# A change to a kernel

A Trainium2 kernel in raw Bass. Each change is traced through the code before it is run; then its result is given, and at the end why.

## The inputs

From the reference program:

~~~python
kernel_name = 'mk_adaln_ffn_d2_seqx_r4_bd91c2'
~~~

The reference program's inputs, by name, type and shape:

~~~text
x: float32 [128, 64, 1024]
cond_128: float32 [128, 128]
fside_S_0: float32 [64]
L0_cond_W0: float32 [128, 128]
L0_cond_b0: float32 [128]
L0_cond_W1: float32 [128, 128]
L0_cond_b1: float32 [128]
L0_cond_W2: float32 [128, 8]
L0_cond_b2: float32 [8]
L0_cond_weight: float32 [8, 64, 64, 1]
L0_cond_bias_k: float32 [8, 64]
L0_ffn_W_base: float32 [1024, 1024]
L0_ffn_b_base: float32 [1024]
L0_ffn_W_gate: float32 [8, 1024]
L0_ffn_W_thr: float32 [1, 1024]
L0_ffn_b_thr: float32 [1]
L0_ffn_A: float32 [8, 16, 1024]
L0_ffn_B: float32 [8, 1024, 16]
L1_cond_weight: float32 [64, 16, 9]
L1_cond_c_weight: float32 [64, 128]
L1_ffn_gate_w: float32 [8, 1024]
L1_ffn_base_w: float32 [1024, 1024]
L1_ffn_base_b: float32 [1024]
L1_ffn_lora_A: float32 [8, 16, 1024]
L1_ffn_lora_B: float32 [8, 1024, 16]
~~~

## The kernel

This version passes the check below. Parts that the changes do not touch are left out, as marked.

~~~python
import concourse.bass as bass
from concourse import mybir
from contextlib import ExitStack
F32 = mybir.dt.float32
F32R = mybir.dt.float32r
U32 = mybir.dt.uint32
ALU = mybir.AluOpType
ACT = mybir.ActivationFunctionType
AX = mybir.AxisListType
P = 128
C = 64
H = 1024
KT = H // P
HB = 512
E_, R_ = 8, 16
ER = E_ * R_
NAG = (ER + E_ + 2, ER + E_)
G, GC = 4, 16
TAPS, REACH = 9, 4
BR = 8
Q = H // BR
EIGHTHS = ((0, 3), (3, 6), (6, 8))
BANK0 = tuple(a * H // BR for a, _ in EIGHTHS)
UP_EIGHTHS = (0, 1, 2, 6, 3, 4, 5, 7)
BANKN = tuple((b - a) * H // BR for a, b in EIGHTHS)
NW = H + NAG[0]
BG = P // GC
HALF_B = BG // 2
SHIFT_ROWS = ((0, 112), (112, P - 1))
SHIFTS = 2 * 16 * len(SHIFT_ROWS)
MODES = 8
MIX_AFTER = (0, 1, 2, 3)
MIX_AFTER_FIRST = (1, 3, 4, 5)
TURN_AFTER, UP_AFTER = 4, 5
PIECES = 4
NC = 4
CH = H // NC
def bcast(ap, axis, n):
    v = ap.unsqueeze(axis)
    shape = list(v.shape)
    shape[axis] = n
    return v.broadcast_to(shape)
def build(nc, x, condw, condr, mixw, l0w, l0b, l0B, convw, l1w, l1b, l1B, out):
    NT = x.shape[0]
    STEPS = NT // P
    x1 = nc.dram_tensor("x1_scratch", [NT, H], F32).ap()
    rows = nc.dram_tensor("row_scratch", [2, STEPS, P], F32).ap()
    atts = nc.dram_tensor("att_scratch", [2, STEPS, MODES], F32).ap()
    with ExitStack() as ctx:
        def sb(name, shape, dt=F32):
            return ctx.enter_context(nc.sbuf_tensor(name, shape, dt))
        def sem(name):
            return ctx.enter_context(nc.semaphore(name))
        stage = sb("stage", [P, KT, NW])
        Whi, Wlo = sb("Whi", [P, KT, NW], F32R), sb("Wlo", [P, KT, NW], F32R)
        Bhi, Blo = sb("Bhi", [P, 2, H], F32R), sb("Blo", [P, 2, H], F32R)
        CT = sb("CT", [P, G, 2, 2, P], F32R)
        shifted = sb("shifted", [P, 2, BR, HALF_B * GC])
        bias = sb("bias", [P, H])
        Xraw = sb("Xraw", [P, 2, H])
        Xhi, Xlo = sb("Xhi", [P, H], F32R), sb("Xlo", [P, H], F32R)
        Y = sb("Y", [P, H])
        Yhi, Ylo = sb("Yhi", [P, 2, H], F32R), sb("Ylo", [P, 2, H], F32R)
        res = sb("res", [P, 2, H])
        outb = sb("outb", [P, 2, H])
# ... lines 66 to 71 left out
        M = sb("M", [P, 2, P], F32R)
# ... lines 73 to 85 left out
        psB = ctx.enter_context(nc.psum_tensor("psB", [P, 6, HB], F32))
        psT = ctx.enter_context(nc.psum_tensor("psT", [P, 2, HB], F32))
        psG, psW = psB[:, 0, :], psB[:, 1, :]
        def turned(par):
            return psB[:, 3 * par + 2, BANKN[2]:BANKN[2] + P]
# ... lines 91 to 108 left out
        b0_in, bias_in = sem("b0_in"), sem("bias_in")
        w_in = [sem(f"w_in{k}") for k in range(KT)]
        l1s_in, conv_zero, conv_in = sem("l1s_in"), sem("conv_zero"), sem("conv_in")
        ident_zero, consts = sem("ident_zero"), sem("consts")
        mm_cond, act_cond, dve_cond = sem("mm_cond"), sem("act_cond"), sem("dve_cond")
        cond_out, att_in = sem("cond_out"), sem("att_in")
        w_hi, w_lo, w_loP = sem("w_hi"), sem("w_lo"), sem("w_loP")
        s_hi, s_lo, s_loP = sem("s_hi"), sem("s_lo"), sem("s_loP")
        base_tile = sem("base_tile")
        x_loaded = [sem(f"x_loaded{p}") for p in range(2)]
        g_loaded = [sem(f"g_loaded{p}") for p in range(2)]
        r_loaded = [sem(f"r_loaded{p}") for p in range(2)]
        row_loaded = [sem(f"row_loaded{p}") for p in range(2)]
        stored = [sem(f"stored{p}") for p in range(2)]
        side_zero, side_out, side_in, y_sum = sem("side_zero"), sem("side_out"), sem("side_in"), sem("y_sum")
        x_hi, x_lo = sem("x_hi"), sem("x_lo")
        prod_ready, agg_ready, m_hi, m_lo = sem("prod_ready"), sem("agg_ready"), sem("m_hi"), sem("m_lo")
        mixed, y_part, y_chunk, yhi_half, ylo_half = sem("mixed"), sem("y_part"), sem("y_chunk"), sem("yhi_half"), sem("ylo_half")
        base_done, ag_copied = sem("base_done"), sem("ag_copied")
        nmax_ready, exp_ready, gate0 = sem("nmax_ready"), sem("exp_ready"), sem("gate0")
        m8_ready, diff_ready, exp2_ready, gate1 = sem("m8_ready"), sem("diff_ready"), sem("exp2_ready"), sem("gate1")
        hw_ready, tr_done, ht_hi, ht_lo = sem("hw_ready"), sem("tr_done"), sem("ht_hi"), sem("ht_lo")
        wts_ready, up_done = sem("wts_ready"), sem("up_done")
        res_ready, rest_added, o_done = sem("res_ready"), sem("rest_added"), sem("o_done")
        def as_f32(ap):
            return ap.bitcast(F32)
        def y_half(ap, layer, h):
            if layer == 0:
                return ap[:, h * HB:(h + 1) * HB]
            return ap.rearrange("p (t n) -> p t n", t=BR)[:, :, h * HALF_B * GC:(h + 1) * HALF_B * GC]
        def run(eng, step):
            def layer(n):
                return n // STEPS if 0 <= n < 2 * STEPS else None
            def peeled(n):
                step(n // 2, n % 2, *(layer(n + d) for d in (-1, 0, 1, 2)))
            for lay in range(2):
                first = lay * STEPS
                peeled(first)
                peeled(first + 1)
                with eng.Fori(first // 2 + 1, (first + STEPS) // 2 - 1) as j:
                    step(j, 0, lay, lay, lay, lay)
                    step(j, 1, lay, lay, lay, lay)
                peeled(first + STEPS - 2)
                peeled(first + STEPS - 1)
        def before(j, par):
            return (j, 0) if par else (j - 1, 1)
        def after(j, par):
            return (j + 1, 0) if par else (j, 1)
        block = ctx.enter_context(nc.Block())
        @block.sync
        def _(sp):
            def load_x(j, par, layer):
                n = 2 * j + par
                if layer == 0:
                    sp.dma_start(Xraw[:, par, 0:H], x[bass.ds(n * P, P), :]).then_inc(x_loaded[par], 16)
                else:
                    dst = Xraw[:, par, :].rearrange("p (b q) -> p b q", b=BG)
                    m = n - STEPS
                    src = x1[bass.ds(m * P, P), :].rearrange("(b i) (r q) -> r i b q", b=BG, r=BR)
                    for r in range(BR):
                        sp.dma_start(dst[r * GC:(r + 1) * GC, :, :], src[r]).then_inc(g_loaded[par], 16)
                sp.dma_start(row[:, par, :], rows[layer, bass.ds(n - layer * STEPS, 1), :].rearrange("a t -> (a t)")
                             .partition_broadcast(P)).then_inc(row_loaded[par], 16)
            sp.dma_start(conds, condw).then_inc(cond_in, 16)
            sp.dma_start(Xraw[:, 0, 0:H], x[0:P, :]).then_inc(x_loaded[0], 16)
            def load_w(ks):
                for k in ks:
                    sp.dma_start(stage[:, k, 0:NW - 1], l0w[k * P:(k + 1) * P, :]).then_inc(w_in[k], 16)
            load_w(range(0, 1))
            sp.wait_ge(dve_cond, 4)
# ... lines 179 to 191 left out
            load_w(range(3, 5))
            sp.dma_start(Xraw[:, 1, 0:H], x[P:2 * P, :]).then_inc(x_loaded[1], 16)
            load_w(range(5, KT))
            sp.dma_start(b0raw, l0B).then_inc(b0_in, 16)
            sp.dma_start(bias[:, :], l0b.partition_broadcast(P)).then_inc(bias_in, 16)
            def step(j, par, lay0, lay, lay1, lay2):
                n = 2 * j + par
                if lay2 is not None:
                    sp.wait_ge(x_hi, n + 1)
                    sp.wait_ge(x_lo, n + 1)
                    if lay == 0:
                        sp.wait_ge(res_ready, n + 1)
                    sp.wait_ge(y_chunk, NC * n + NC)
                    if lay2 == 1:
                        sp.wait_ge(stored[par], 16 * (j - STEPS // 2 + 2))
                    load_x(j + 1, par, lay2)
                if lay == 0 and isinstance(j, int) and n == 0:
                    sp.wait_ge(w_hi, KT)
                    sp.wait_ge(w_lo, KT // 2)
                    sp.wait_ge(w_loP, KT // 2)
                    sp.dma_start(b1raw, l1B).then_inc(l1s_in, 16)
                    sp.wait_ge(conv_zero, 1)
                    for r in range(BR):
                        to = craw[r * GC:(r + 1) * GC, :, :, :].rearrange("p g w (t o) -> p g w t o", o=GC)
                        t0, t1 = max(0, r - REACH), min(BR, r + REACH + 1)
                        u0 = t0 + REACH - r
                        sp.dma_start(to[:, :, 0, t0:t1, :], convw[:, :, u0:u0 + t1 - t0, :]).then_inc(conv_in, 16)
                        if r < REACH:
                            t0, t1, u0 = r + REACH, BR, 0
                        else:
                            t0, t1, u0 = 0, r - REACH + 1, BR + REACH - r
                        sp.dma_start(to[:, :, 1, t0:t1, :], convw[:, :, u0:u0 + t1 - t0, :]).then_inc(conv_in, 16)
                if isinstance(j, int) and n == STEPS - 1:
                    sp.dma_start(bias[:, :], l1b.partition_broadcast(P)).then_inc(bias_in, 16)
                if lay1 == 1:
                    for h in range(2):
                        shift(*after(j, par), h)
                if lay0 is not None:
                    store(*before(j, par), lay0)
                if isinstance(j, int) and n in (1, STEPS - 2):
                    if n > 1:
                        sp.wait_ge(s_hi, 3)
                        sp.wait_ge(s_loP, 2)
                    for k in range(0, KT // 2) if n == 1 else range(KT // 2, KT):
                        sp.dma_start(stage[:, k, 0:H + NAG[1]], l1w.rearrange("(p k) n -> p k n", p=P)[:, k, :])\
                            .then_inc(w_in[k], 16)
                if lay1 == 1:
                    sp.dma_start(res[:, 1 - par, :], x1[bass.ds((n + 1 - STEPS) * P, P), :])\
                        .then_inc(r_loaded[1 - par], 16)
            def shift(j, par, h):
                m = 2 * j + par - STEPS
                sp.wait_ge(side_out, NC * m + 2 * h + 2)
                if isinstance(m, int) and m == 0:
                    sp.wait_ge(side_zero, 1)
                else:
                    sp.wait_ge(y_sum, 2 * m + h - 1)
                for p0, p1 in SHIFT_ROWS:
                    sp.dma_start(shifted[p0 + 1:p1 + 1, h, 0:REACH, :], side[p0:p1, h, 0:REACH, :])\
                        .then_inc(side_in, 16)
                    sp.dma_start(shifted[p0:p1, h, REACH:BR, :], side[p0 + 1:p1 + 1, h, REACH:BR, :])\
                        .then_inc(side_in, 16)
            def store(j, par, layer):
                n = 2 * j + par
                sp.wait_ge(o_done, n + 1)
                to = x1 if layer == 0 else out
                sp.dma_start(to[bass.ds((n - layer * STEPS) * P, P), :], outb[:, par, :]).then_inc(stored[par], 16)
            run(sp, step)
            store(STEPS - 1, 1, 1)
            for par in range(2):
                sp.wait_ge(stored[par], 16 * STEPS)
        @block.gpsimd
        def _(pool):
            pool.memset(ident[:, :], 0.0).then_inc(ident_zero, 1)
            pool.wait_ge(ident_zero, 1)
            pool.affine_select(out=ident[:, :], in_=ident[:, :], compare_op=ALU.not_equal, fill=1.0, base=0,
                               pattern=[[-1, P]], channel_multiplier=1).then_inc(consts, 1)
            for e in range(E_):
                last = pool.memset(iota[:, e:e + 1], float(e))
            last.then_inc(consts, 1)
            pool.memset(as_f32(M[:, :, :]), 0.0)
            pool.memset(stage[:, :, NW - 1:NW], 0.0).then_inc(consts, 1)
            pool.memset(shifted[:, :, :, :], 0.0).then_inc(side_zero, 1)
            def split_lo(k, layer):
                pool.wait_ge(w_hi, KT * layer + k + 1)
                w = H + NAG[layer]
                pool.tensor_tensor(Wlo[:, k, 0:w], stage[:, k, 0:w], as_f32(Whi[:, k, 0:w]), ALU.subtract)\
                    .then_inc(w_loP, 1)
            def low_x(j, par, layer):
                n = 2 * j + par
                w = H // PIECES
                pool.wait_ge(x_hi, n + 1)
                for i in range(PIECES):
                    piece = slice(i * w, (i + 1) * w)
                    last = pool.tensor_tensor(Xlo[:, piece], Xraw[:, par, piece], as_f32(Xhi[:, piece]), ALU.subtract)
                last.then_inc(x_lo, 1)
# ... lines 287 to 313 left out
            residual(0, 0, 0)
            def step(j, par, lay0, lay, lay1, lay2):
                n = 2 * j + par
                if isinstance(j, int) and n == 0:
                    pool.wait_ge(w_hi, KT)
                    pool.wait_ge(w_lo, KT // 2)
                    pool.wait_ge(w_loP, KT // 2)
                    pool.memset(craw, 0.0).then_inc(conv_zero, 1)
                if isinstance(j, int) and n == STEPS - 1:
                    for k in range(1, KT - 2, 2):
                        split_lo(k, 1)
                if lay2 is not None:
                    low_x(j + 1, par, lay2)
                if isinstance(j, int) and n == STEPS - 1:
                    split_lo(KT - 1, 1)
                if lay1 is not None:
                    residual(*after(j, par), lay1)
                if isinstance(j, int) and n == 1:
                    pool.wait_ge(s_hi, 2)
                    pool.tensor_tensor(Blo[:, 1, :], b1raw, as_f32(Bhi[:, 1, :]), ALU.subtract).then_inc(s_loP, 1)
                    pool.wait_ge(s_hi, 3)
                    pool.tensor_tensor(CT[:, :, 1, :, :], craw, as_f32(CT[:, :, 0, :, :]), ALU.subtract)\
                        .then_inc(s_loP, 1)
            run(pool, step)
        @block.scalar
        def _(act):
            act.dma_start(condrs, condr.partition_broadcast(P)).then_inc(condr_in, 16)
            for a in range(2):
                act.dma_start(mixT[a * C:(a + 1) * C, :, :], mixw).then_inc(mix_in, 16)
            def high_x(j, par, layer):
                n = 2 * j + par
                if layer == 0:
                    act.wait_ge(x_loaded[par], 16 * (j + 1))
                else:
                    act.wait_ge(g_loaded[par], 16 * BR * (j - STEPS // 2 + 1))
                if not (isinstance(n, int) and n == 0):
                    act.wait_ge(mixed, NC * n)
                nc.scalar.copy(Xhi[:, :], Xraw[:, par, :]).then_inc(x_hi, 1)
            def high_m(n):
                act.wait_ge(agg_ready, n + 1)
                nc.scalar.copy(M[0:C, 0, 0:C], agg[0:C, :])
                nc.scalar.copy(M[C:P, 0, C:P], agg[C:P, :]).then_inc(m_hi, 1)
            def split_y(j, par, layer, halves):
                n = 2 * j + par
                if 0 in halves and not (isinstance(j, int) and j == 0):
                    act.wait_ge(base_done, n - 1)
                for h in halves:
                    if layer == 0:
                        act.wait_ge(y_chunk, NC * n + 2 * h + 2)
                    else:
                        act.wait_ge(y_sum, 2 * (n - STEPS) + h + 1)
                    nc.scalar.copy(y_half(Yhi[:, par, :], layer, h), y_half(Y[:, :], layer, h)).then_inc(yhi_half, 1)
            def copy_side(j, par, c):
                m = 2 * j + par - STEPS
                act.wait_ge(y_chunk, NC * (m + STEPS) + c + 1)
                if isinstance(m, int) and m == 0:
                    act.wait_ge(agg_ready, STEPS)
                else:
                    act.wait_ge(side_in, SHIFTS * (2 * m + c // 2 - 1))
                bank = psT[:, c % 2, :].rearrange("p (b s t o) -> p b s t o", b=2, s=2, t=BR)
                to = side[:, c // 2, :, :].rearrange("p t (b o) -> p b t o", b=HALF_B)
                b = 2 * (c % 2)
                nc.scalar.copy(to[:, b:b + 2], bank[:, :, 1]).then_inc(side_out, 1)
            def split_w(k, layer):
                act.wait_ge(w_in[k], 16 * (layer + 1))
                if layer:
                    if k < KT - 1:
                        act.wait_ge(base_tile, k + 1)
                    else:
                        act.wait_ge(base_done, STEPS)
                w = H + NAG[layer]
                nc.scalar.copy(Whi[:, k, 0:w], stage[:, k, 0:w]).then_inc(w_hi, 1)
            act.wait_ge(mm_cond, 1)
            nc.scalar.activation(h0, psG[:, 0:P], ACT.Gelu, bias=b0s).then_inc(act_cond, 1)
            act.wait_ge(mm_cond, 3)
            nc.scalar.activation(h1, psW[:, 0:P], ACT.Gelu, bias=b1s).then_inc(act_cond, 1)
            high_x(0, 0, 0)
            act.wait_ge(dve_cond, 2)
            for a in range(2):
                nc.scalar.activation(ex[:, a, :], lg[:, a, :], ACT.Exp, bias=nmx2[:, a:a + 1],
                                     accum_out=sum2[:, a:a + 1]).then_inc(act_cond, 1)
            act.wait_ge(consts, 3)
            for k in range(2):
                split_w(k, 0)
            high_m(0)
            for k in range(2, KT // 2):
                split_w(k, 0)
            split_y(0, 0, 0, range(2))
            high_x(0, 1, 0)
            high_m(1)
            for k in range(KT // 2, KT):
                split_w(k, 0)
            act.wait_ge(b0_in, 16)
            nc.scalar.copy(Bhi[:, 0, :], b0raw).then_inc(s_hi, 1)
            def step(j, par, lay0, lay, lay1, lay2):
                n = 2 * j + par
                last_of_0 = isinstance(j, int) and n == STEPS - 1
                if lay0 is not None:
                    weigh(*before(j, par), lay0)
                for c in range(NC):
                    if last_of_0:
                        split_w(c, 1)
                    if lay1 == 1:
                        copy_side(*after(j, par), c)
                if lay1 is not None:
                    split_y(*after(j, par), lay1, range(0, 1))
                if lay1 == 1 and lay0 is not None:
                    high_ht(*before(j, par))
                if lay2 is not None and not last_of_0:
                    high_x(j + 1, par, lay2)
                if lay1 != 1 and lay0 is not None:
                    high_ht(*before(j, par))
                if lay1 is not None:
                    split_y(*after(j, par), lay1, range(1, 2))
                if lay2 == 0:
                    high_m(n + 2)
                if last_of_0:
                    for k in range(KT // 2, KT - 2):
                        split_w(k, 1)
                    high_x(j + 1, par, lay2)
                if isinstance(j, int) and n == 1:
                    act.wait_ge(l1s_in, 16)
                    nc.scalar.copy(Bhi[:, 1, :], b1raw).then_inc(s_hi, 1)
                    act.wait_ge(conv_in, 16 * 2 * BR)
                    nc.scalar.copy(CT[:, :, 0, :, :], craw).then_inc(s_hi, 1)
                if isinstance(j, int) and n == STEPS - 1:
                    for k in range(KT - 2, KT):
                        split_w(k, 1)
            def weigh(j, par, layer):
                n = 2 * j + par
                if layer == 0:
                    act.wait_ge(nmax_ready, n + 1)
                    nc.scalar.activation(eg, ag[:, ER:ER + E_], ACT.Exp, bias=nmax, accum_out=den[:, 0:1])
                    nc.scalar.activation(texp, ag[:, ER + E_:ER + E_ + 1], ACT.Exp, bias=nbthr, scale=-1.0)\
                        .then_inc(exp_ready, 1)
                else:
                    act.wait_ge(diff_ready, n - STEPS + 1)
                    nc.scalar.activation(e2, diff, ACT.Exp).then_inc(exp2_ready, 1)
            def high_ht(j, par):
                n = 2 * j + par
                act.wait_ge(tr_done, n + 1)
                nc.scalar.copy(HThi[:, :], turned(par)).then_inc(ht_hi, 1)
            run(act, step)
# ... lines 457 to 459 left out
        def _(dve):
            def mixing_matrix(n):
                nc.vector.tensor_tensor(prod, mixT, bcast(attv(n), 2, C), ALU.mult)\
                    .then_inc(prod_ready, 1)
                dve.wait_ge(prod_ready, n + 1)
                if not (isinstance(n, int) and n == 0):
                    dve.wait_ge(m_hi, n)
                nc.vector.tensor_reduce(agg[:, :], prod.rearrange("p k o -> p o k"), AX.X, ALU.add)\
                    .then_inc(agg_ready, 1)
            def low_m(n):
                dve.wait_ge(agg_ready, n + 1)
                dve.wait_ge(m_hi, n + 1)
                nc.vector.tensor_tensor(M[0:C, 1, 0:C], agg[0:C, :], as_f32(M[0:C, 0, 0:C]), ALU.subtract)
                nc.vector.tensor_tensor(M[C:P, 1, C:P], agg[C:P, :], as_f32(M[C:P, 0, C:P]), ALU.subtract)\
                    .then_inc(m_lo, 1)
            def attv(n):
                if isinstance(n, int):
                    return attb[:, n, :]
                return attb[:, bass.ds(n, 1), :].rearrange("p a k -> p (a k)")
            def evacuate_y(j, par, layer, chunks):
                n = 2 * j + par
                if 0 in chunks:
                    dve.wait_ge(row_loaded[par], 16 * (j + 1))
                for c in chunks:
                    h = c // 2
                    dve.wait_ge(mixed, NC * n + c + 1)
                    if not (isinstance(n, int) and n == 0):
                        dve.wait_ge(yhi_half, 2 * n + (h - 1 if layer == 0 else 0))
                    if layer == 0:
                        bank = psT[:, c % 2, :].rearrange("p (b s n) -> p b s n", b=2, s=2)
                        y = Y[:, c * CH:(c + 1) * CH].rearrange("p (b n) -> p b n", b=2)
                        nc.vector.tensor_tensor(y, bank[:, :, 0, :], bcast(row[:, par, :], 1, 2), ALU.add).then_inc(y_part, 1)
                        dve.wait_ge(y_part, NC * n + c + 1)
                        nc.vector.tensor_tensor(y, bank[:, :, 1, :], y, ALU.add).then_inc(y_chunk, 1)
                    else:
                        bank = psT[:, c % 2, :].rearrange("p (b s t o) -> p b s t o", b=2, s=2, t=BR)
                        y = Y[:, :].rearrange("p (t b o) -> p b t o", t=BR, b=BG)[:, 2 * c:2 * c + 2]
                        add = bcast(row[:, par, c * 2 * GC:(c + 1) * 2 * GC].rearrange("p (b o) -> p b o", b=2), 2, BR)
                        nc.vector.tensor_tensor(y, bank[:, :, 0], add, ALU.add).then_inc(y_chunk, 1)
            def add_shifted(j, par, h):
                m = 2 * j + par - STEPS
                dve.wait_ge(side_in, SHIFTS * (2 * m + h + 1))
                dve.wait_ge(y_chunk, NC * (m + STEPS) + 2 * h + 2)
                y = y_half(Y[:, :], 1, h)
                nc.vector.tensor_tensor(y, shifted[:, h, :, :], y, ALU.add).then_inc(y_sum, 1)
            def split_y(j, par, layer, halves):
                n = 2 * j + par
                for h in halves:
                    dve.wait_ge(yhi_half, 2 * n + h + 1)
                    nc.vector.tensor_tensor(y_half(Ylo[:, par, :], layer, h), y_half(Y[:, :], layer, h),
                                            as_f32(y_half(Yhi[:, par, :], layer, h)), ALU.subtract).then_inc(ylo_half, 1)
            def split_w(k, layer):
                dve.wait_ge(w_hi, KT * layer + k + 1)
                w = H + NAG[layer]
                nc.vector.tensor_tensor(Wlo[:, k, 0:w], stage[:, k, 0:w], as_f32(Whi[:, k, 0:w]), ALU.subtract)\
                    .then_inc(w_lo, 1)
            def add_rest(j, par):
                n = 2 * j + par
                r0, r1 = EIGHTHS[2]
                rest = res[:, par, r0 * Q:r1 * Q]
                dve.wait_ge(res_ready, n + 1)
                nc.vector.tensor_tensor(rest, psB[:, 3 * par + 2, 0:BANKN[2]], rest, ALU.add).then_inc(rest_added, 1)
            def emit(j, par, layer):
                n = 2 * j + par
                dve.wait_ge(up_done, n + 1)
                dve.wait_ge(rest_added, n + 1)
                if not (isinstance(j, int) and j == 0):
                    dve.wait_ge(stored[par], 16 * j)
                to = outb[:, par, :].rearrange("p (r q) -> p r q" if layer == 0 else "p (q r) -> p r q", r=BR)
                for b, (r0, r1) in enumerate(EIGHTHS):
                    if b < 2:
                        product = psB[:, 3 * par + b, 0:BANKN[b]].rearrange("p (r q) -> p r q", q=Q)
                    else:
                        product = psB[:, 3 * par:3 * par + 2, BANKN[0]:HB]
                    last = nc.vector.tensor_tensor(
                        to[:, r0:r1, :], product,
                        res[:, par, :].rearrange("p (r q) -> p r q", r=BR)[:, r0:r1, :], ALU.add)
                last.then_inc(o_done, 1)
            dve.wait_ge(condr_in, 16)
# ... lines 539 to 555 left out
            nc.vector.tensor_tensor(crow.rearrange("p (a o) -> p a o", a=2),
                                    psT[0:STEPS, 0, 0:P].rearrange("p (a o) -> p a o", a=2),
                                    bcast(cbs, 1, 2), ALU.add).then_inc(dve_cond, 1)
            nc.vector.tensor_scalar(nbthr, bthrs, -1.0, None, ALU.mult).then_inc(dve_cond, 1)
            dve.wait_ge(att_in, 32)
            dve.wait_ge(mix_in, 32)
# ... lines 562 to 592 left out
            def gates1(j, par, logits):
# ... lines 594 to 601 left out
                dve.wait_ge(exp2_ready, n + 1)
                nc.vector.tensor_scalar(s2, e2, 1.0, None, ALU.add).then_inc(gate1, 1)
                dve.wait_ge(gate1, g + 3)
                nc.vector.reciprocal(r2, s2).then_inc(gate1, 1)
# ... lines 606 to 611 left out
            def weigh(j, par, layer):
                n = 2 * j + par
                w = NAG[layer]
                bank = psB[:, 3 * par + 2, BANKN[2]:BANKN[2] + w]
                dve.wait_ge(base_done, n + 1)
                nc.vector.tensor_copy(ag[:, 0:w], bank).then_inc(ag_copied, 1)
                (gates0 if layer == 0 else gates1)(j, par, bank[:, ER:ER + E_]).then_inc(wts_ready, 1)
                dve.wait_ge(wts_ready, n + 1)
                dve.wait_ge(ag_copied, n + 1)
                if not (isinstance(n, int) and n == 0):
                    dve.wait_ge(tr_done, n)
                nc.vector.tensor_tensor(hw[:, :].rearrange("p (e r) -> p e r", e=E_),
                                        ag[:, 0:ER].rearrange("p (e r) -> p e r", e=E_),
                                        bcast(wts, 2, R_), ALU.mult).then_inc(hw_ready, 1)
            def low_ht(j, par):
                n = 2 * j + par
                dve.wait_ge(ht_hi, n + 1)
                nc.vector.tensor_tensor(HTlo[:, :], turned(par), as_f32(HThi[:, :]), ALU.subtract).then_inc(ht_lo, 1)
            def step(j, par, lay0, lay, lay1, lay2):
                n = 2 * j + par
                last_of_0 = isinstance(j, int) and n == STEPS - 1
                if lay0 is not None:
                    weigh(*before(j, par), lay0)
                if isinstance(j, int) and n == STEPS:
                    split_w(KT - 2, 1)
                if lay1 is not None:
                    evacuate_y(*after(j, par), lay1, range(0, 1))
                if last_of_0:
                    split_w(0, 1)
                if lay1 is not None:
                    evacuate_y(*after(j, par), lay1, range(1, 2))
                if lay2 == 0:
                    mixing_matrix(n + 2)
                if lay1 is not None:
                    evacuate_y(*after(j, par), lay1, range(2, 3))
                if last_of_0:
                    split_w(2, 1)
                if lay1 == 0:
                    split_y(*after(j, par), lay1, range(0, 1))
                if lay1 == 1:
                    add_shifted(*after(j, par), 0)
                if lay1 is not None:
                    evacuate_y(*after(j, par), lay1, range(3, NC))
                if lay1 == 1:
                    split_y(*after(j, par), lay1, range(0, 1))
                if lay0 is not None:
                    low_ht(*before(j, par))
                    add_rest(*before(j, par))
                if lay1 == 0:
                    split_y(*after(j, par), lay1, range(1, 2))
                if lay1 == 1:
                    add_shifted(*after(j, par), 1)
                if lay2 == 0:
                    low_m(n + 2)
                if last_of_0:
                    split_w(4, 1)
                if lay0 is not None:
                    emit(*before(j, par), lay0)
                if lay1 == 1:
                    split_y(*after(j, par), lay1, range(1, 2))
            run(dve, step)
            weigh(STEPS - 1, 1, 1)
            low_ht(STEPS - 1, 1)
            add_rest(STEPS - 1, 1)
            emit(STEPS - 1, 1, 1)
        @block.tensor
        def _(pe):
            mm = nc.tensor.matmul
            def mix(j, par, layer, c):
                n = 2 * j + par
                if c == 0:
                    pe.wait_ge(x_hi, n + 1)
                    pe.wait_ge(x_lo, n + 1)
                    if layer == 0:
                        pe.wait_ge(m_hi, n + 1)
                        pe.wait_ge(m_lo, n + 1)
                    elif isinstance(j, int) and n == STEPS:
                        pe.wait_ge(s_hi, 3)
                        pe.wait_ge(s_loP, 2)
                if layer == 1 and not (isinstance(j, int) and n == STEPS and c < 2):
                    pe.wait_ge(side_out, NC * (n - STEPS) + c - 1)
                elif not (isinstance(n, int) and n == 0 and c < 2):
                    pe.wait_ge(y_chunk, NC * n + c - 1)
                for t in range(2):
                    to = psT[:, c % 2, t * 2 * P:(t + 1) * 2 * P]
                    k = 2 * c + t
                    xs = slice(k * P, (k + 1) * P)
                    if layer == 0:
                        mm(to, Xhi[:, xs], M[:, :, :].rearrange("p s n -> p (s n)"), start=True, stop=False)
                        last = mm(to[:, 0:P], Xlo[:, xs], M[:, 0, :], start=False, stop=True)
                    else:
                        hi, lo = (CT[:, k % G, s, :, :].rearrange("p w n -> p (w n)") for s in range(2))
                        mm(to, Xhi[:, xs], hi, start=True, stop=False)
                        mm(to, Xhi[:, xs], lo, start=False, stop=False)
                        last = mm(to, Xlo[:, xs], hi, start=False, stop=True)
                last.then_inc(mixed, 1)
            def base(j, par, layer, k):
                n = 2 * j + par
                if layer == 0 and k % (KT // 2) == 0:
                    pe.wait_ge(yhi_half, 2 * n + 1 + 2 * k // KT)
                    pe.wait_ge(ylo_half, 2 * n + 1 + 2 * k // KT)
                if layer == 1 and k == 0:
                    pe.wait_ge(yhi_half, 2 * n + 2)
                    pe.wait_ge(ylo_half, 2 * n + 2)
                if k == 0 and not (isinstance(j, int) and j == 0):
                    pe.wait_ge(o_done, n - 1)
                if isinstance(j, int) and n in (0, STEPS):
                    pe.wait_ge(w_hi, KT * layer + k + 1)
                    pe.wait_ge(w_loP if k % 2 else w_lo, KT // 2 * layer + k // 2 + 1)
                yh, yl = Yhi[:, par, k * P:(k + 1) * P], Ylo[:, par, k * P:(k + 1) * P]
                for y, w in ((yh, Whi), (yh, Wlo), (yl, Whi)):
                    for b in range(3):
                        cols = BANKN[b] + (NAG[layer] if b == 2 else 0)
                        last = mm(psB[:, 3 * par + b, 0:cols], y, w[:, k, BANK0[b]:BANK0[b] + cols],
                                  start=(k == 0 and y is yh and w is Whi), stop=(k == KT - 1 and y is yl))
                if isinstance(j, int) and n == STEPS - 1 and k < KT - 1:
                    last.then_inc(base_tile, 1)
                if k == KT - 1:
                    last.then_inc(base_done, 1)
            def turn(j, par):
                n = 2 * j + par
                pe.wait_ge(hw_ready, n + 1)
                if isinstance(n, int) and n == 0:
                    pe.wait_ge(consts, 1)
                mm(turned(par), hw[:, :], ident[:, :], start=True, stop=True, is_transpose=True).then_inc(tr_done, 1)
            def up(j, par, layer):
                n = 2 * j + par
                if isinstance(n, int) and n == 0:
                    pe.wait_ge(s_hi, 1)
                    pe.wait_ge(s_lo, 1)
                pe.wait_ge(ht_hi, n + 1)
                pe.wait_ge(ht_lo, n + 1)
                for y, w in ((HThi, Bhi), (HThi, Blo), (HTlo, Bhi)):
                    for b in range(2):
                        last = mm(psB[:, 3 * par + b, :], y[:, :], w[:, layer, b * HB:(b + 1) * HB],
                                  start=False, stop=(y is HTlo), skip_group_check=True)
                last.then_inc(up_done, 1)
            pe.wait_ge(cond_in, 16)
            mm(psG[:, 0:P], w0s, emb, start=True, stop=True).then_inc(mm_cond, 1)
            for a in range(2):
                last = mm(psT[0:STEPS, 0, a * C:(a + 1) * C], emb[:, a * STEPS:(a + 1) * STEPS], cws,
                          start=True, stop=True)
            last.then_inc(mm_cond, 1)
            pe.wait_ge(act_cond, 1)
            mm(psW[:, 0:P], w1s, h0, start=True, stop=True).then_inc(mm_cond, 1)
            pe.wait_ge(act_cond, 2)
            for a in range(2):
                last = mm(psG[0:STEPS, 128 + a * E_:128 + (a + 1) * E_], h1[:, a * STEPS:(a + 1) * STEPS], w2s,
                          start=True, stop=True)
            last.then_inc(mm_cond, 1)
            pe.wait_ge(dve_cond, 6)
            pe.wait_ge(consts, 3)
            for c in range(NC):
                mix(0, 0, 0, c)
            def step(j, par, lay0, lay, lay1, lay2):
                mix_after = MIX_AFTER_FIRST if isinstance(j, int) and j == 0 and par == 0 else MIX_AFTER
                for k in range(KT):
                    base(j, par, lay, k)
                    if k == TURN_AFTER and lay0 is not None:
                        turn(*before(j, par))
                    if k in mix_after and lay1 is not None:
                        mix(*after(j, par), lay1, mix_after.index(k))
                    if k == UP_AFTER and lay0 is not None:
                        up(*before(j, par), lay0)
            run(pe, step)
            turn(STEPS - 1, 1)
            up(STEPS - 1, 1, 1)
_OUT = ((128, 64, 1024), "float32")
def kernel(**inputs):
    import numpy as np
    import concourse.bacc as bacc
    from concourse.bass_utils import run_bass_kernel_spmd
    a = {k: np.asarray(v) for k, v in inputs.items()}
    def rq(w):
        return w.reshape(*w.shape[:-1], Q, BR).swapaxes(-1, -2).reshape(w.shape)
    def up(w):
        return rq(w).reshape(ER, BR, Q)[:, UP_EIGHTHS, :].reshape(ER, H)
# ... lines 789 to 807 left out
    for name, v in arrays.items():
        v = np.ascontiguousarray(v)
        feeds[f"in_{name}"] = v
        args.append(nc.dram_tensor(f"in_{name}", v.shape, mybir.dt.from_np(v.dtype), kind="ExternalInput").ap())
    out = nc.dram_tensor("out", (a["x"].shape[0] * C, H), F32, kind="ExternalOutput").ap()
# ... lines 813 to 816 left out
~~~

## The check

Each version is built for the chip and then run in the instruction-level simulator with its race detector on. The run must end, and the outputs must be finite and agree with the reference within bounds. A version can fail by a data race, a semaphore race, a deadlock, NaN or inf, wrong values, a read of memory that it has not written, or a refusal by the build. The simulator fills memory that was never written with NaN and refuses most reads of bytes that still belong to an earlier tile. The race detector takes semaphore waits and drains, with what follows from them, as order. Queue order serves between TensorE's matmuls and transposes, except in the row-tile case below; on another engine it does not order a compute instruction's write after an earlier compute instruction's read, whatever the distance. It also counts as data races, when nothing orders them, two engines on one PSUM bank and 32-partition quadrant, reads included; two matmuls from different row tiles of one tiling mode into one bank and quadrant; and two Pool instructions in which different Q7 cores both read or both write the same 16 partitions, the cores being counted from each operand's start partition. A wait on an engine's compute instruction covers its earlier compute instructions. Most reads of SBUF or PSUM bytes last written under another tensor's name are refused, padding included.

## Change 1, to the kernel above

~~~diff
--- before.py
+++ after.py
@@ -30,8 +30,9 @@
 SHIFTS = 2 * 16 * len(SHIFT_ROWS)
 MODES = 8
 MIX_AFTER = (0, 1, 2, 3)
+CONV_AFTER = (0, 0, 1, 1)
 MIX_AFTER_FIRST = (1, 3, 4, 5)
-TURN_AFTER, UP_AFTER = 4, 5
+TURN_AFTER, UP_AFTER = (4, 2), (5, 3)
 PIECES = 4
 NC = 4
 CH = H // NC
@@ -44,6 +45,7 @@
     NT = x.shape[0]
     STEPS = NT // P
     x1 = nc.dram_tensor("x1_scratch", [NT, H], F32).ap()
+    x1b = nc.dram_tensor("x1_block_scratch", [NT, H], F32).ap()
     rows = nc.dram_tensor("row_scratch", [2, STEPS, P], F32).ap()
     atts = nc.dram_tensor("att_scratch", [2, STEPS, MODES], F32).ap()
     with ExitStack() as ctx:
@@ -120,6 +122,7 @@
         r_loaded = [sem(f"r_loaded{p}") for p in range(2)]
         row_loaded = [sem(f"row_loaded{p}") for p in range(2)]
         stored = [sem(f"stored{p}") for p in range(2)]
+        blocked = [sem(f"blocked{p}") for p in range(2)]
         side_zero, side_out, side_in, y_sum = sem("side_zero"), sem("side_out"), sem("side_in"), sem("y_sum")
         x_hi, x_lo = sem("x_hi"), sem("x_lo")
         prod_ready, agg_ready, m_hi, m_lo = sem("prod_ready"), sem("agg_ready"), sem("m_hi"), sem("m_lo")
@@ -162,11 +165,7 @@
                 if layer == 0:
                     sp.dma_start(Xraw[:, par, 0:H], x[bass.ds(n * P, P), :]).then_inc(x_loaded[par], 16)
                 else:
-                    dst = Xraw[:, par, :].rearrange("p (b q) -> p b q", b=BG)
-                    m = n - STEPS
-                    src = x1[bass.ds(m * P, P), :].rearrange("(b i) (r q) -> r i b q", b=BG, r=BR)
-                    for r in range(BR):
-                        sp.dma_start(dst[r * GC:(r + 1) * GC, :, :], src[r]).then_inc(g_loaded[par], 16)
+                    sp.dma_start(Xraw[:, par, :], x1b[bass.ds((n - STEPS) * P, P), :]).then_inc(g_loaded[par], 16)
                 sp.dma_start(row[:, par, :], rows[layer, bass.ds(n - layer * STEPS, 1), :].rearrange("a t -> (a t)")
                              .partition_broadcast(P)).then_inc(row_loaded[par], 16)
             sp.dma_start(conds, condw).then_inc(cond_in, 16)
@@ -204,6 +203,7 @@
                     sp.wait_ge(y_chunk, NC * n + NC)
                     if lay2 == 1:
                         sp.wait_ge(stored[par], 16 * (j - STEPS // 2 + 2))
+                        sp.wait_ge(blocked[par], 16 * BG * (j - STEPS // 2 + 2))
                     load_x(j + 1, par, lay2)
                 if lay == 0 and isinstance(j, int) and n == 0:
                     sp.wait_ge(w_hi, KT)
@@ -255,6 +255,11 @@
                 sp.wait_ge(o_done, n + 1)
                 to = x1 if layer == 0 else out
                 sp.dma_start(to[bass.ds((n - layer * STEPS) * P, P), :], outb[:, par, :]).then_inc(stored[par], 16)
+                if layer == 0:
+                    blocks = x1b[bass.ds(n * P, P), :].rearrange("(r i) (b q) -> b i r q", r=BR, b=BG)
+                    for b in range(BG):
+                        sp.dma_start(blocks[b], outb[b * GC:(b + 1) * GC, par, :].rearrange("p (r q) -> p r q", r=BR))\
+                            .then_inc(blocked[par], 16)
             run(sp, step)
             store(STEPS - 1, 1, 1)
             for par in range(2):
@@ -345,7 +350,7 @@
                 if layer == 0:
                     act.wait_ge(x_loaded[par], 16 * (j + 1))
                 else:
-                    act.wait_ge(g_loaded[par], 16 * BR * (j - STEPS // 2 + 1))
+                    act.wait_ge(g_loaded[par], 16 * (j - STEPS // 2 + 1))
                 if not (isinstance(n, int) and n == 0):
                     act.wait_ge(mixed, NC * n)
                 nc.scalar.copy(Xhi[:, :], Xraw[:, par, :]).then_inc(x_hi, 1)
@@ -410,18 +415,23 @@
                 last_of_0 = isinstance(j, int) and n == STEPS - 1
                 if lay0 is not None:
                     weigh(*before(j, par), lay0)
-                for c in range(NC):
-                    if last_of_0:
-                        split_w(c, 1)
-                    if lay1 == 1:
+                if lay1 == 1:
+                    for c in range(NC):
                         copy_side(*after(j, par), c)
+                        if last_of_0 and c == 1:
+                            split_w(0, 1)
+                if last_of_0:
+                    for k in range(1, KT // 2):
+                        split_w(k, 1)
+                if lay1 == 1 and not last_of_0:
+                    high_ht(*before(j, par))
+                    if lay2 is not None:
+                        high_x(j + 1, par, lay2)
                 if lay1 is not None:
                     split_y(*after(j, par), lay1, range(0, 1))
-                if lay1 == 1 and lay0 is not None:
-                    high_ht(*before(j, par))
-                if lay2 is not None and not last_of_0:
+                if lay1 == 0 and lay2 is not None:
                     high_x(j + 1, par, lay2)
-                if lay1 != 1 and lay0 is not None:
+                if (lay1 != 1 or last_of_0) and lay0 is not None:
                     high_ht(*before(j, par))
                 if lay1 is not None:
                     split_y(*after(j, par), lay1, range(1, 2))
@@ -525,6 +535,10 @@
                 dve.wait_ge(rest_added, n + 1)
                 if not (isinstance(j, int) and j == 0):
                     dve.wait_ge(stored[par], 16 * j)
+                    if layer == 0:
+                        dve.wait_ge(blocked[par], 16 * BG * j)
+                    elif isinstance(j, int) and j == STEPS // 2:
+                        dve.wait_ge(blocked[par], 16 * BG * j)
                 to = outb[:, par, :].rearrange("p (r q) -> p r q" if layer == 0 else "p (q r) -> p r q", r=BR)
                 for b, (r0, r1) in enumerate(EIGHTHS):
                     if b < 2:
@@ -634,41 +648,47 @@
                     weigh(*before(j, par), lay0)
                 if isinstance(j, int) and n == STEPS:
                     split_w(KT - 2, 1)
-                if lay1 is not None:
-                    evacuate_y(*after(j, par), lay1, range(0, 1))
-                if last_of_0:
+                if lay1 == 0:
+                    evacuate_y(*after(j, par), 0, range(0, 2))
+                    if lay2 == 0:
+                        mixing_matrix(n + 2)
+                    evacuate_y(*after(j, par), 0, range(2, 3))
+                    split_y(*after(j, par), 0, range(0, 1))
+                    evacuate_y(*after(j, par), 0, range(3, NC))
+                    if lay0 is not None:
+                        low_ht(*before(j, par))
+                        add_rest(*before(j, par))
+                    split_y(*after(j, par), 0, range(1, 2))
+                    if lay2 == 0:
+                        low_m(n + 2)
+                    if lay0 is not None:
+                        emit(*before(j, par), lay0)
+                elif last_of_0:
+                    evacuate_y(*after(j, par), 1, range(0, 2))
                     split_w(0, 1)
-                if lay1 is not None:
-                    evacuate_y(*after(j, par), lay1, range(1, 2))
-                if lay2 == 0:
-                    mixing_matrix(n + 2)
-                if lay1 is not None:
-                    evacuate_y(*after(j, par), lay1, range(2, 3))
-                if last_of_0:
+                    evacuate_y(*after(j, par), 1, range(2, NC))
                     split_w(2, 1)
-                if lay1 == 0:
-                    split_y(*after(j, par), lay1, range(0, 1))
-                if lay1 == 1:
                     add_shifted(*after(j, par), 0)
-                if lay1 is not None:
-                    evacuate_y(*after(j, par), lay1, range(3, NC))
-                if lay1 == 1:
-                    split_y(*after(j, par), lay1, range(0, 1))
-                if lay0 is not None:
+                    split_y(*after(j, par), 1, range(0, 1))
                     low_ht(*before(j, par))
                     add_rest(*before(j, par))
-                if lay1 == 0:
-                    split_y(*after(j, par), lay1, range(1, 2))
-                if lay1 == 1:
                     add_shifted(*after(j, par), 1)
-                if lay2 == 0:
-                    low_m(n + 2)
-                if last_of_0:
+                    split_y(*after(j, par), 1, range(1, 2))
                     split_w(4, 1)
-                if lay0 is not None:
                     emit(*before(j, par), lay0)
-                if lay1 == 1:
-                    split_y(*after(j, par), lay1, range(1, 2))
+                elif lay1 == 1:
+                    evacuate_y(*after(j, par), 1, range(NC))
+                    low_ht(*before(j, par))
+                    add_rest(*before(j, par))
+                    add_shifted(*after(j, par), 0)
+                    emit(*before(j, par), lay0)
+                    split_y(*after(j, par), 1, range(0, 1))
+                    add_shifted(*after(j, par), 1)
+                    split_y(*after(j, par), 1, range(1, 2))
+                else:
+                    low_ht(*before(j, par))
+                    add_rest(*before(j, par))
+                    emit(*before(j, par), lay0)
             run(dve, step)
             weigh(STEPS - 1, 1, 1)
             low_ht(STEPS - 1, 1)
@@ -712,7 +732,6 @@
                     pe.wait_ge(ylo_half, 2 * n + 1 + 2 * k // KT)
                 if layer == 1 and k == 0:
                     pe.wait_ge(yhi_half, 2 * n + 2)
-                    pe.wait_ge(ylo_half, 2 * n + 2)
                 if k == 0 and not (isinstance(j, int) and j == 0):
                     pe.wait_ge(o_done, n - 1)
                 if isinstance(j, int) and n in (0, STEPS):
@@ -720,6 +739,8 @@
                     pe.wait_ge(w_loP if k % 2 else w_lo, KT // 2 * layer + k // 2 + 1)
                 yh, yl = Yhi[:, par, k * P:(k + 1) * P], Ylo[:, par, k * P:(k + 1) * P]
                 for y, w in ((yh, Whi), (yh, Wlo), (yl, Whi)):
+                    if layer == 1 and k == 0 and y is yl:
+                        pe.wait_ge(ylo_half, 2 * n + 2)
                     for b in range(3):
                         cols = BANKN[b] + (NAG[layer] if b == 2 else 0)
                         last = mm(psB[:, 3 * par + b, 0:cols], y, w[:, k, BANK0[b]:BANK0[b] + cols],
@@ -764,14 +785,16 @@
             for c in range(NC):
                 mix(0, 0, 0, c)
             def step(j, par, lay0, lay, lay1, lay2):
-                mix_after = MIX_AFTER_FIRST if isinstance(j, int) and j == 0 and par == 0 else MIX_AFTER
+                first = isinstance(j, int) and j == 0 and par == 0
+                mix_after = MIX_AFTER_FIRST if first else CONV_AFTER if lay1 == 1 else MIX_AFTER
                 for k in range(KT):
                     base(j, par, lay, k)
-                    if k == TURN_AFTER and lay0 is not None:
+                    if k == TURN_AFTER[lay] and lay0 is not None:
                         turn(*before(j, par))
-                    if k in mix_after and lay1 is not None:
-                        mix(*after(j, par), lay1, mix_after.index(k))
-                    if k == UP_AFTER and lay0 is not None:
+                    for c in range(NC):
+                        if k == mix_after[c] and lay1 is not None:
+                            mix(*after(j, par), lay1, c)
+                    if k == UP_AFTER[lay] and lay0 is not None:
                         up(*before(j, par), lay0)
             run(pe, step)
             turn(STEPS - 1, 1)
~~~

### Trace

1. Hunks in order.
- Constants: `CONV_AFTER`, and `TURN_AFTER, UP_AFTER` become pairs indexed by layer.
- New DRAM tensor `x1b`; new semaphores `blocked[0..1]`.
- `load_x` layer 1: one DMA from `x1b` into `Xraw[:, par, :]`, adding 16 to `g_loaded`.
- SP `step`: extra wait on `blocked[par]` before a layer-1 load.
- `store` layer 0: eight more DMAs, `outb` to `x1b`, `blocked[par]` +128.
- `high_x`: `g_loaded` wait rescaled.
- ACT `step`: `copy_side`, `split_w`, `high_ht`, `high_x` reordered.
- `emit`: waits on `blocked`.
- DVE `step`: rewritten per case; `evacuate_y`, `add_shifted`, `emit`, `split_y` move.
- PE `base`: layer-1 `ylo_half` wait moves to the first `yl` product.
- PE `step`: new mix, turn and up positions.

2. Is the x1b layout the old gather? NT = 128*64 = 8192 and STEPS = 64. `"(r i) (b q) -> b i r q"` gives x1b[16r+i, 128b+q] = outb[16b+i, 128r+q]. The old gather put x1[16b+i, 128r+q] at Xraw[16r+i, 128b+q]. Both sides of each DMA are [16, 8, 128], and the SBUF side's partitions sit in dim 0. The values agree.

3. Do the counts match? Each layer-1 load now adds 16, and ACT waits for `16 * (j - STEPS // 2 + 1)`: at j=32 this is 16, at j=63 it is 512. For `blocked`, the load made at j=31 waits for 128, the store of j=0. The load made at j=62 waits for 128*32 = 4096, all 32 stores of that parity. The store of n=63 is issued by SP in step 64, well before step 125. Arithmetic closes, with no hang.

4. Can groups of `blocked` mix? `emit(j)` in layer 0 waits `blocked[par] >= 128*j` before `o_done`, and the next store waits `o_done`. One group per parity is in flight, and only group totals are waited for. That closes it.

5. Is outb protected at the layer turn? Layer-1 emits wait on `blocked` only under `isinstance(j, int) and j == STEPS // 2`. Emit of n=64 is called from peeled step 65 with before(32,1) = (32,0), an int, so it waits for 4096 on `blocked[0]`. Emit of n=65 is called from step 66. That is the first trip of `Fori(33, 63)`, where before gives `(j - 1, 1)` from the loop value. The other branches treat this value as not an int, so no `blocked[1]` wait is emitted. The eight block DMAs of n=63 read `outb[:, 1, :]`, and of the store semaphores DVE then waits only for `stored[1] >= 512`, which the separate x1 DMA meets. The Trainium skill says completion is not FIFO per issuing engine. So step 66 has no direct `blocked[1]` wait before that write.

6. ACT and PE order in steady layer 1, n=80, m=17 for tile 81. PE: base(0), mix 0, mix 1, base(1), mix 2, mix 3, base(2), turn, base(3), up. Mix 2 waits `side_out >= 4*17+1`, which ACT supplies after DVE's chunk 0. ACT's `high_ht` then waits `tr_done >= 80` from turn of tile 79, which needs DVE's `weigh` at the top of its step. DVE evacuates four chunks, then `low_ht`, `add_rest`, `add_shifted` 0, `emit`. `up` waits `ht_lo`, issued ahead of `emit`. `high_x` for tile 82 waits `mixed >= 4*82`, met once mix 3 of tile 81 ends. No cycle appears.

7. Step 63, where l1w is split. ACT runs `copy_side` 0 and 1, then `split_w(0)` behind `base_tile >= 1`, then 2 and 3. DVE evacuates chunks 0 and 1, then `split_w(0, 1)` waits `w_hi >= 9`, which ACT gives after `side_out` 2. Then chunks 2 and 3, then `split_w(2, 1)` waits `w_hi >= 11`, behind `base_tile` 3, which PE reaches after its mixes. It advances.

8. Moved `ylo_half` wait: the yh products of k=0 read only Yhi, Whi and Wlo, and `yhi_half >= 2n+2` is kept. The first yl product waits `2 * n + 2`, and later k follow it on PE. Step 66 and all others are covered.

9. `side_in` is one counter for both halves of `shifted`. Each `shift` issues 4 DMAs of 16, so SHIFTS = 64 per half. DVE reads half 0 after `dve.wait_ge(side_in, SHIFTS * (2 * m + h + 1))`: 64 for m=0, h=0. Can half 1's DMAs be in flight at that wait? SP issues them after `sp.wait_ge(side_out, NC * m + 2 * h + 2)` = 4, plus `side_zero` (m=0) or `y_sum >= 2m`, the previous tile's. None of these waits on half 0's `side_in`.

10. Before the change, `side_out` 4 needed `y_chunk` of chunk 3, and DVE evacuated chunk 3 only after `add_shifted(..., 0)`. So the wait for 64 was passed before half 1 could be issued. The diff removes exactly this: in `elif last_of_0`, `evacuate_y(..., range(2, NC))` now precedes `add_shifted(..., 0)`, with `split_w(2, 1)` between them. The steady branch has `evacuate_y(..., range(NC))` first too.

11. Could `copy_side` restore it? For c=2,3 it waits `side_in >= SHIFTS * (2 * m)`, the previous tile's total; at m=0 it waits `agg_ready`. Neither mentions half 0 of this tile. In numbers at n=63: side_out reaches 2 and SP issues four DMAs (up to 64). side_out reaches 4 and SP issues four more. DVE then waits for 64 with 128 pending. Three of the first group (48) and one of the second (16) also make 64. The Trainium skill warns of this: two in-flight DMAs on one semaphore let a later one's early completions fill the count. For m=17 the wait for 64*35 has the same defect.

12. Consequence: `shifted[:, 0]` can be read before its last DMA lands. The cause is the ambiguous wait itself, since half 1's increments are not ordered with it.

13. Weighing. Values, shapes and progress look sound. The ambiguous `side_in` wait occurs first, in step 63, and on every schedule nothing orders half 1's increments after it. The absent `blocked[1]` wait of step 66 would come later. The stale read of `shifted` belongs to the first fault, so a semaphore race is the forecast, with a data race as the alternative report.

Verdict before the run: it fails with a semaphore race (chance of passing: 5 in 100).

### Result

The version failed with a semaphore race.

~~~text
SemaphoreRace: DVE (I-1707) waits for semaphore $144 side_in >= 64, which can be met by SP (I-309) (incremented it to 16), SP (I-310) (incremented it to 32), SP (I-311) (incremented it to 48), SP (I-312) (incremented it to 64) and also by SP (I-315) (incremented it to 80), SP (I-316) (incremented it to 96), SP (I-317) (incremented it to 112), SP (I-318) (incremented it to 128): on hardware the wait may pass after either.
~~~

## Trying a fix

Steps 9 to 12 found it: I-309 to I-312 are half 0's DMAs, I-315 to I-318 half 1's, and either group helps `side_in` reach 64. Each half needs its own counter. A `blocked[1]` wait for the emit of step 5 is added too.

~~~diff
--- before.py
+++ after.py
@@ -124,5 +124,6 @@
         stored = [sem(f"stored{p}") for p in range(2)]
         blocked = [sem(f"blocked{p}") for p in range(2)]
-        side_zero, side_out, side_in, y_sum = sem("side_zero"), sem("side_out"), sem("side_in"), sem("y_sum")
+        side_zero, side_out, y_sum = sem("side_zero"), sem("side_out"), sem("y_sum")
+        side_in = [sem(f"side_in{h}") for h in range(2)]
         x_hi, x_lo = sem("x_hi"), sem("x_lo")
         prod_ready, agg_ready, m_hi, m_lo = sem("prod_ready"), sem("agg_ready"), sem("m_hi"), sem("m_lo")
@@ -248,7 +249,7 @@
                 for p0, p1 in SHIFT_ROWS:
                     sp.dma_start(shifted[p0 + 1:p1 + 1, h, 0:REACH, :], side[p0:p1, h, 0:REACH, :])\
-                        .then_inc(side_in, 16)
+                        .then_inc(side_in[h], 16)
                     sp.dma_start(shifted[p0:p1, h, REACH:BR, :], side[p0 + 1:p1 + 1, h, REACH:BR, :])\
-                        .then_inc(side_in, 16)
+                        .then_inc(side_in[h], 16)
             def store(j, par, layer):
                 n = 2 * j + par
@@ -375,5 +376,5 @@
                     act.wait_ge(agg_ready, STEPS)
                 else:
-                    act.wait_ge(side_in, SHIFTS * (2 * m + c // 2 - 1))
+                    act.wait_ge(side_in[c // 2], SHIFTS * m)
                 bank = psT[:, c % 2, :].rearrange("p (b s t o) -> p b s t o", b=2, s=2, t=BR)
                 to = side[:, c // 2, :, :].rearrange("p t (b o) -> p b t o", b=HALF_B)
@@ -509,5 +510,5 @@
             def add_shifted(j, par, h):
                 m = 2 * j + par - STEPS
-                dve.wait_ge(side_in, SHIFTS * (2 * m + h + 1))
+                dve.wait_ge(side_in[h], SHIFTS * (m + 1))
                 dve.wait_ge(y_chunk, NC * (m + STEPS) + 2 * h + 2)
                 y = y_half(Y[:, :], 1, h)
@@ -538,6 +539,6 @@
                     if layer == 0:
                         dve.wait_ge(blocked[par], 16 * BG * j)
-                    elif isinstance(j, int) and j == STEPS // 2:
-                        dve.wait_ge(blocked[par], 16 * BG * j)
+                    else:
+                        dve.wait_ge(blocked[par], 16 * BG * (STEPS // 2))
                 to = outb[:, par, :].rearrange("p (r q) -> p r q" if layer == 0 else "p (q r) -> p r q", r=BR)
                 for b, (r0, r1) in enumerate(EIGHTHS):
~~~

Each `side_in[h]` gains 64 per tile, and the next tile's DMAs of that half wait on `y_sum`, which follows DVE's wait for the previous 64*(m+1). ACT's wait for 64*m precedes the `side_out` that releases them. Layer-1 emits wait for 4096 on `blocked[par]`, its final total, so no deadlock arises. The remaining risk is one more semaphore, left-out lines naming `side_in`, or a fault in the reordered steps that the first report hid. Chance of passing: 86 in 100.

The patched version passed the check.

The run confirms that two `side_in` counters clear the reported race and that no fault hidden behind it remains for the check; the patched version was not run on a chip. It cures the fault and keeps the new evacuation order and the block copies. The `blocked` wait in later layer-1 emits repeats one already met, adding no new order. No run tested that hunk alone.

## Why change 1 failed

The deciding rule comes from the check and its message: a wait must not be reachable with the help of an increment that it does not count and that nothing orders after the wait or after the increments that it counts. Before the change, DVE evacuated chunk 3 only after `add_shifted(..., 0)`, so half 1 could not be issued until that wait had passed. A chip could read stale bytes of `shifted` (not run).

The trace in hindsight. The forecast was right. Steps 9 to 11 decided it, and they hold. They rest on printed lines alone. The absence of a `blocked[1]` wait before tile 65's emit, which step 5 found, was not reported by the failing run. The patched version adds the wait together with the first repair, so no run shows what the check would have reported without it. Step 6's finding of no cycle also depends on `residual`, whose lines are left out, and on `res_ready`, which `add_rest` waits for and no printed line raises; the patched version's run ended, which agrees with it.

To carry over. When a consumer's wait is moved later on its engine, check whether its old place kept a second group of DMAs on the same semaphore from being issued; if so, and no other order takes its place, the shared counter no longer identifies which group landed.
